# A change to a kernel

A Trainium2 kernel in raw Bass. Each change is traced through the code before it is run; then its result is given, and at the end why.

## The inputs

From the reference program:

~~~python
kernel_name = 'mk_decoder_postln_d1_seqx_r8_f940e2'
~~~

The reference program's inputs, by name, type and shape:

~~~text
x: float32 [16, 128, 256]
fside_S2_0: float32 [128]
ctx_2048: float32 [16, 128, 256]
L0_attn_wq: float32 [256, 256]
L0_attn_wk: float32 [256, 256]
L0_attn_wv: float32 [256, 256]
L0_attn_wo: float32 [256, 256]
L0_attn_fq1_w: float32 [16, 16]
L0_attn_fq1_b: float32 [16]
L0_attn_fq2_w: float32 [16, 16]
L0_attn_fq2_b: float32 [16]
L0_attn_fk1_w: float32 [16, 16]
L0_attn_fk1_b: float32 [16]
L0_attn_fk2_w: float32 [16, 16]
L0_attn_fk2_b: float32 [16]
L0_attn_norm_w: float32 [16]
L0_xattn_k: float32 [16, 256]
L0_ffn_gate_W_packed: int32 [2048, 128]
L0_ffn_gate_scales: float32 [2048, 8]
L0_ffn_up_W_packed: int32 [2048, 128]
L0_ffn_up_scales: float32 [2048, 8]
L0_ffn_down_W_packed: int32 [256, 1024]
L0_ffn_down_scales: float32 [256, 64]
~~~

## The kernel

This version passes the check below. Parts that the changes do not touch are left out, as marked.

~~~python
import concourse.bass as bass
from concourse import mybir
from contextlib import ExitStack
F32 = mybir.dt.float32
F32R = mybir.dt.float32r
I32 = mybir.dt.int32
F16 = mybir.dt.float16
ALU = mybir.AluOpType
ACT = mybir.ActivationFunctionType
AX = mybir.AxisListType
P = 128
B, S, D = 16, 128, 256
H, DK = 16, 16
NB = 4
G = B // NB
T = NB * S
KT = D // P
HT = 8
CH, CI = 16, 8
F = 2048
NT = F // P
# ... lines 22 to 24 left out
NU_S = KT * NB
# ... lines 26 to 28 left out
def count(eng, sem, per_group, g, k):
    value = per_group * g + k
    if isinstance(value, int) and value <= 0:
        return
    eng.wait_ge(sem, value)
def nothing(*_):
    pass
def decoder_layer(nc, x, xT, ctx, ctxT, wq, wk, wvT, woT, fT, bias, skip, toep,
# ... lines 37 to 40 left out
    xT_v = xT.rearrange("(k p) t -> p k t", p=P)
    ctxT_v = ctxT.rearrange("(k p) t -> p k t", p=P)
    with ExitStack() as stack:
        def sb(name, shape, dt=F32):
            return stack.enter_context(nc.sbuf_tensor(name, shape, dt))
        def sem(name):
            return stack.enter_context(nc.semaphore(name))
        fold_hi = sb("fold_hi", [P, 4, KT, D], F32R)
        fold_lo = sb("fold_lo", [P, 4, KT, D], F32R)
# ... lines 50 to 64 left out
        with ExitStack() as early:
            def sbe(name, shape, dt=F32):
                return early.enter_context(nc.sbuf_tensor(name, shape, dt))
            wv_sb = sbe("wv_sb", [P, KT, D])
            xT_sb = sbe("xT_sb", [P, KT, T])
# ... lines 70 to 73 left out
        xT_hi = sb("xT_hi", [P, KT, T], F32R)
        x_sb = sb("x_sb", [P, NB, D])
        ctxT_sb = sb("ctxT_sb", [P, KT, T])
        res_sb = ctxT_sb[:].rearrange("p k (b t) -> p (k b t)", b=NB).rearrange("p (b f) -> p b f", f=D)
        gate_q = sb("gate_q", [P, 2, T])
# ... lines 79 to 81 left out
        qT_sb = sb("qT_sb", [P, KT, T])
        rms_sb = x1T_sb = qT_sb
        kT_sb = sb("kT_sb", [P, KT, T])
# ... lines 85 to 93 left out
        x2_sb = sb("x2_sb", [P, NB, D])
        qbd = sb("qbd", [P, 4, T])
# ... lines 96 to 98 left out
        front_ps = stack.enter_context(nc.psum_tensor("front_bank", [P, 4, T], F32))
        psum = [None] * 4 + [stack.enter_context(nc.psum_tensor(f"bank{i}", [P, T], F32)) for i in range(4, 8)]
        fb = [front_ps[:, i, :] for i in range(4)]
        def o_part(mt):
            return front_ps[:, :, 256 + mt * S:256 + (mt + 1) * S]
        def factor_part(mt):
            return front_ps[:, :, mt * S:(mt + 1) * S]
        def by_seq(tile, mt):
# ... lines 107 to 112 stand in the diff
        ld_fold, ld_wo, ld_factors, ld_small, ld_xT, ld_x, ld_ctxT, ld_ctx, stored = sems(
            "ld_fold", "ld_wo", "ld_factors", "ld_small", "ld_xT", "ld_x", "ld_ctxT", "ld_ctx", "stored")
        ld_w = sems("ld_w_even", "ld_w_odd")
        ld_toep = sems(*[f"ld_toep{i}" for i in range(NTOEP)])
        fold_mm, proj_mm, v_mm, s_mm, o_mm, ms_mm, rT_mm, wo_mm, x1T_mm = sems(
            "fold_mm", "proj_mm", "v_mm", "s_mm", "o_mm", "ms_mm", "rT_mm", "wo_mm", "x1T_mm")
        y_mm, cT_mm, skip_mm, x2T_mm, gate_mm, up_mm, down_mm = sems(
            "y_mm", "cT_mm", "skip_mm", "x2T_mm", "gate_mm", "up_mm", "down_mm")
        foldhi_ready, foldlo_ready, wvhi_ready, wvlo_ready, xhi_ready, xlo_ready = sems(
            "foldhi_ready", "foldlo_ready", "wvhi_ready", "wvlo_ready", "xhi_ready", "xlo_ready")
        q2_ready, v_ready, sq_ready, wide_ready, rT_ready, x1T_ready = sems(
            "q2_ready", "v_ready", "sq_ready", "wide_ready", "rT_ready", "x1T_ready")
        x2hi_ready, gelu_ready, ihi_ready, whi_ready = sems(
            "x2hi_ready", "gelu_ready", "ihi_ready", "whi_ready")
        dve_const, bd_ready, qk_ready, sm_ready, on_ready, z_ready, conv_ready = sems(
            "dve_const", "bd_ready", "qk_ready", "sm_ready", "on_ready", "z_ready", "conv_ready")
        ms_ready, newton_step, rms_ready, half_ready, sk_ready, x2lo_ready, inter_ready, ilo_ready = sems(
            "ms_ready", "newton_step", "rms_ready", "half_ready", "sk_ready", "x2lo_ready", "inter_ready", "ilo_ready")
        shifted, masked, deq_ready, wlo_ready = sems("shifted", "masked", "deq_ready", "wlo_ready")
        y_ready, st_ready, mv_ready, ve_ready, ln_ready = (
            sems(*[f"{n}{i}" for i in (1, 2, 3)]) for n in ("y_ready", "st_ready", "mv_ready", "ve_ready", "ln_ready"))
# ... lines 134 to 144 left out
        x2T_hi = sb("x2T_hi", [P, 2, T], F32R)
# ... lines 146 to 168 left out
        slots[7] = [("factor", 0), pause, pause]
        slots[8] = [("outproj", 0), ("outproj", 1), pause]
        slots[9] = [("norm", 0), pause, ("x1T", 0)]
# ... lines 172 to 174 left out
        last_slots = [[] for _ in range(NT)]
# ... lines 176 to 181 left out
        last_slots[13], last_slots[14], last_slots[15] = join[0:3], join[3:6], [("norm2", 0)]
        def stages(g, s, third):
            now = (last_slots if g == G - 1 else slots)[s]
            cut = ((0, 0, 0, 0), (0, 1, 1, 1), (0, 1, 2, 2), (0, 1, 2, 3), (0, 1, 2, 4), (0, 1, 3, 5))[len(now)]
# ... lines 186 to 192 stand in the diff
        def is_last(g):
            return g == G - 1
# ... lines 195 to 201 stand in the diff
                for _ in range(times):
                    for n in pieces:
                        unpack(n)
                        break
            def run(g, stages):
                for name, k in stages:
                    if name in front:
                        front[name](g, k)
            def slot(prev, g, s, times=(0, 0, 0)):
                for i, part in enumerate((gate, up, down)):
                    beside(times[i])
                    part(prev, s)
                    if g is not None:
                        run(g, stages(g, s, i))
            beside(START)
            turn(None, None, 0, lambda pair: beside(1))
            for s in range(NT):
                for stage in slots[s]:
# ... lines 220 to 226 stand in the diff
                turn(g - 2, g - 1, g)
                for s in range(NT):
                    slot(g - 1, g, s)
            turn(G - 2, G - 1, None)
            for s in range(NT):
                slot(G - 1, None, s)
            finish()
        def spread_waits(eng, g, u):
            mt, b = u // NB, u % NB
            count(eng, qk_ready, 4, g, 2 * mt + 1)
            if u >= 4:
                count(eng, s_mm, NU_S, g, u - 3)
            elif u < 2:
                count(eng, y_mm, 16, g, 0)
                count(eng, conv_ready, 16, g, 0)
            return mt, b
# ... lines 243 to 266 stand in the diff
                sp.dma_start(raw_w[:, u % 2, :], codes[:, c * QC:(c + 1) * QC]).then_inc(ld_w[u % 2], 16)
                src = scales[:, c * QC:(c + 1) * QC].unsqueeze(1).broadcast_to([HT, P // HT, QC])
                sp.dma_start(raw_s[:, u % 2, :], src).then_inc(ld_w[u % 2], 16)
            fetch(0)
# ... lines 271 to 281 stand in the diff
                pair = slice(2 * j, 2 * j + 2)
                at = (G - 1) * NB + 2 * j
                sp.dma_start(out_v[:, at:at + 2, :], res_sb[:, pair]).then_inc(last_stored, 16)
            sp.wait_ge(stored, 16 * (G - 1))
            sp.wait_ge(last_stored, 32)
        @block.gpsimd
        def _(pool):
# ... lines 289 to 295 left out
            masks = ((head_one, HT, DK), (skip_mat, CH, CI))
# ... lines 297 to 313 left out
            def spread(g, u):
                mt, b = spread_waits(pool, g, u)
                nc.gpsimd.tensor_tensor(q_two[:, u % 4, 0:2],
                                        qT_sb[:, mt, b * S:(b + 1) * S].unsqueeze(1).broadcast_to([P, 2, S]),
                                        half_sel[:].unsqueeze(2).broadcast_to([P, 2, S]),
                                        ALU.mult).then_inc(spread_ready[1], 1)
            def score(g, u):
                if u + 2 < NU_S and u % 2:
                    spread(g, u + 2)
            def norm(g, _):
# ... lines 324 to 338 left out
            def products(g, h):
# ... lines 340 to 344 left out
                for kt in range(KT):
# ... lines 346 to 349 left out
                    nc.gpsimd.tensor_tensor(pairs(kv_sb, h % 2)[:, kt], v_i, c_j, ALU.mult).then_inc(kv_ready, 1)
            def turn(done, prev, g, beside=nothing):
                if prev is not None and not is_last(prev):
                    rstd(prev, 1)
                if g is not None:
                    for pair in range(4):
                        beside(pair)
                    spread(g, 1)
                if done is not None:
                    rstd(done, 2)
                    at = done * NB if isinstance(done, int) else pool.snap(done * NB)
                    count(pool, res_ready, NB, done, NB)
                    pool.dma_start(out_v[:, bass.ds(at, NB), :], res_sb).then_inc(stored, 16)
# ... lines 363 to 367 left out
        def _(act):
            def split_x(g):
                for kt in range(KT):
                    count(act, ld_xT, 16, g, 16)
                    nc.scalar.activation(xT_hi[:, kt, :], xT_sb[:, kt, :], ACT.Copy)\
                        .then_inc(xhi_ready, 1)
# ... lines 374 to 378 left out
            for i in range(4):
                if i == 2:
                    split_x(0)
                act.wait_ge(fold_mm, i + 1)
                nc.scalar.activation(fold_hi[:, i].rearrange("p k n -> p (k n)"), fb[i][:, :], ACT.Copy)\
                    .then_inc(foldhi_ready, 1)
            act.wait_ge(ld_wo, 32)
            nc.scalar.activation(wv_hi[:], wv_sb[:], ACT.Copy).then_inc(wvhi_ready, 1)
            act.wait_ge(filled, 6)
            act.wait_ge(bd_ready, 1)
            def unpack(step):
                n = step - 1
                if 0 <= n < NU:
                    m, c = units[n]
                    act.wait_ge(deq_ready, n + 1)
                    nc.scalar.activation(ffn_hi[:, m, :, c * QC:(c + 1) * QC], weight[:, n % 2], ACT.Copy)\
                        .then_inc(whi_ready, 1)
            def proj(g, p):
                is_q = p % 4 == 0
                count(act, proj_mm, 8, g, p + 1)
# ... lines 399 to 405 stand in the diff
                count(act, v_mm, 2, g, j + 1)
# ... lines 407 to 413 stand in the diff
                    last = nc.scalar.activation(q_two[:, u % 4, k], qT_sb[:, mt, b * S:(b + 1) * S],
                                                ACT.Copy, scale=half_sel[:, k:k + 1])
                last.then_inc(spread_ready[0], 1)
            def score(g, u):
# ... lines 418 to 423 stand in the diff
                nc.scalar.activation(by_seq(rms_sb, mt), o_part(mt), ACT.Square).then_inc(sq_ready, 1)
            def wide(g, _):
                count(act, ms_mm, 2, g, 2)
                count(act, rms_ready, 1, g, 1)
                nc.scalar.activation(rms_sb[:].rearrange("p k (n e) -> p (k n) e", e=DK),
                                     inv_rms[:].unsqueeze(2).broadcast_to([P, NB * H, DK]), ACT.Copy)\
                    .then_inc(wide_ready, 1)
            def factor(g, _):
                count(act, rT_mm, 2, g, 2)
                for mt in range(KT):
                    nc.scalar.activation(by_seq(fac_sb, mt), factor_part(mt), ACT.Copy).then_inc(rT_ready, 1)
            def x1T(g, _):
                for j in range(KT):
                    count(act, x1T_mm, 2, g, j + 1)
                    nc.scalar.activation(x1T_sb[:, j, :], fb[2 + j][:, :], ACT.Copy).then_inc(x1T_ready, 1)
# ... lines 439 to 443 left out
                act.dma_start(toep_sb[:, h % NTOEP, :], toep[h]).then_inc(ld_toep[h % NTOEP], 16)
            def conv(g, h):
                if h + NTOEP - 1 < CH:
                    load_filter(g, h + NTOEP - 1)
# ... lines 448 to 456 stand in the diff
                        beside(p // 2)
# ... lines 458 to 466 stand in the diff
                count(act, gate_mm, NT, g, n + 1)
                if n >= 2:
                    count(act, down_mm, NT, g, n - 1)
                nc.scalar.activation(inter[:, n % 2, :], gate_ps[:, :], ACT.Gelu_apprx_tanh).then_inc(gelu_ready, 1)
            def inner_hi(g, n):
                count(act, inter_ready, NT, g, n + 1)
                if n >= 2:
                    count(act, down_mm, NT, g, n - 1)
                nc.scalar.activation(inter_hi[:, n % 2, :], inter[:, n % 2, :], ACT.Copy).then_inc(ihi_ready, 1)
            schedule(act, turn, {"score": score, "squares": squares, "wide": wide, "factor": factor, "x1T": x1T,
                                 "norm": norm, "conv": conv},
                     gelu, inner_hi, nothing, unpack, nothing)
        @block.vector
        def _(dve):
            def split_x(g):
                for kt in range(KT):
                    count(dve, xhi_ready, 2, g, kt + 1)
                    nc.vector.tensor_tensor(xT_lo[:, kt, :], xT_sb[:, kt, :],
                                            xT_hi[:, kt, :].bitcast(F32), ALU.subtract).then_inc(xlo_ready, 1)
# ... lines 486 to 496 left out
            nc.vector.tensor_scalar(b_small[:, 5:6], b_small[:, 1:2], DK ** -0.5, None, ALU.mult).then_inc(bd_ready, 1)
            dve.wait_ge(ld_wo, 32)
            nc.vector.tensor_scalar(wo_sb[:], wo_sb[:], b_small[:, 4:5], None, ALU.mult).then_inc(dve_const, 1)
            for i in range(4):
# ... lines 501 to 503 left out
                nc.vector.tensor_tensor(fold_lo[:, i].rearrange("p k n -> p (k n)"), fb[i][:, :],
                                        fold_hi[:, i].rearrange("p k n -> p (k n)").bitcast(F32), ALU.subtract)\
                    .then_inc(foldlo_ready, 1)
# ... lines 507 to 534 left out
            def proj(g, p):
                mt, is_q = p // 4, p % 4 == 1
                count(dve, proj_mm, 8, g, p + 1)
                count(dve, q2_ready, 4, g, p // 2 + 1)
                if is_q:
# ... lines 540 to 546 stand in the diff
                if u == NU_S:
                    return
                count(dve, s_mm, NU_S, g, u + 1)
                count(dve, o_mm, NU_S, g, u)
                nc.vector.tensor_tensor(sc_sb.rearrange("p (r k) c -> p r k c", k=2),
# ... lines 552 to 557 stand in the diff
                    count(dve, wide_ready, 1, g, 0)
                nc.vector.tensor_scalar(mean_sq[:], fb[0][:, 0:NB * H], 1.0 / DK, RMS_EPS, ALU.mult, ALU.add)\
                    .then_inc(ms_ready, 1)
                count(dve, ms_ready, 1, g, 1)
# ... lines 562 to 575 left out
            def factor(g, _):
# ... lines 577 to 597 left out
            def normalise(g, ln, tile, into):
                for b in range(NB):
                    if b % 2 == 0:
                        count(dve, rstd_ready[ln], 2, g, b // 2 + 1)
                    nc.vector.tensor_scalar(into[:, b, :], tile[:, b, :], mv[:, ln, b, 0:1], ve[:, ln, b:b + 1],
                                            ALU.subtract, ALU.mult).then_inc(ln_ready[ln], 1)
            def outproj(g, j):
# ... lines 605 to 607 left out
                nc.vector.tensor_tensor(both, fb[j][:, :], both, ALU.add).then_inc(y_ready[0], 1)
                count(dve, y_ready[0], 2, g, j + 1)
                stats(g, 0, x_sb, j)
            def norm(g, _):
# ... lines 612 to 615 left out
            def conv_sum(g, h):
                count(dve, y_mm, 16, g, h + 1)
                count(dve, ld_ctxT, 16, g, 16)
                if h >= 2:
                    count(dve, conv_ready, 16, g, h - 1)
                for lt in range(KT):
                    c_i = channels(ctxT_sb, lt, h).unsqueeze(2).broadcast_to([P, NB, CI, CI])
                    last = nc.vector.tensor_tensor(pairs(z_sb, h % 2)[:, lt],
                                                   fb[h % 2][:, :].rearrange("p (k b j i) -> p k b j i", k=KT, b=NB, i=CI)[:, lt],
                                                   c_i, ALU.mult)
                last.then_inc(z_ready, 1)
                count(dve, z_ready, 16, g, h + 1)
                nc.vector.tensor_reduce(conv_sb[:, :, :, h * CI:(h + 1) * CI], pairs(z_sb, h % 2), AX.X, ALU.add)\
                    .then_inc(conv_ready, 1)
            def pair_of(tile, j):
                return tile[:, 2 * j:2 * j + 2].rearrange("p b f -> p (b f)")
            def gated_skip(g, j):
                count(dve, skip_mm, 2, g, j + 1)
                nc.vector.tensor_tensor(pair_of(ctx_sb, j), skip_bank(g, j)[:, :], pair_of(ctx_sb, j), ALU.mult)\
                    .then_inc(sk_ready, 1)
            def add_conv(g, j):
                count(dve, cT_mm, 2, g, j + 1)
                nc.vector.tensor_tensor(pair_of(x_sb, j), fb[2 + j][:, :], pair_of(x_sb, j), ALU.add)\
                    .then_inc(half_ready, 1)
            def add_skip(g, j):
                count(dve, half_ready, 2, g, j + 1)
                count(dve, sk_ready, 2, g, j + 1)
                nc.vector.tensor_tensor(pair_of(x_sb, j), pair_of(x_sb, j), pair_of(ctx_sb, j), ALU.add)\
                    .then_inc(y_ready[1], 1)
# ... lines 645 to 647 left out
            def x2_rest(g, j):
                add_skip(g, j)
                count(dve, y_ready[1], 2, g, j + 1)
                stats(g, 1, x_sb, j)
            def join(g, k):
# ... lines 653 to 657 left out
                elif k == 2:
                    add_conv(g, 0)
                    add_conv(g, 1)
                elif k == 3:
                    x2_rest(g, 0)
                elif k == 4:
                    add_skip(g, 1)
                else:
                    count(dve, y_ready[1], 2, g, 2)
                    stats(g, 1, x_sb, 1)
            def norm2(g, _):
                normalise(g, 1, x_sb, x2_of(g))
            def total(done):
                count(dve, down_mm, NT, done, NT)
                for j in range(2):
                    nc.vector.tensor_tensor(res_sb[:, 2 * j:2 * j + 2].rearrange("p b f -> p (b f)"), down_ps[j][:, :],
                                            x2_of(done)[:, 2 * j:2 * j + 2].rearrange("p b f -> p (b f)"), ALU.add)\
                        .then_inc(y_ready[2], 1)
            def turn(done, prev, g, beside=nothing):
# ... lines 677 to 682 stand in the diff
                    if not isinstance(g, int) or g:
                        split_x(g)
                if done is not None:
                    total(done)
                if prev is not None:
                    x2_half(prev, 0)
                    x2_rest(prev, 0)
                if g is not None:
                    proj(g, 1)
                    beside(0)
                if prev is not None:
                    x2_half(prev, 1)
                if g is not None:
                    proj(g, 3)
                    beside(1)
                if prev is not None:
                    x2_rest(prev, 1)
                if g is not None:
                    proj(g, 5)
                    beside(2)
                if prev is not None:
                    if done is not None:
                        count(dve, y_ready[2], 2, done, 2)
                    normalise(prev, 1, x_sb, x2_sb)
                if g is not None:
                    proj(g, 7)
                    beside(3)
                if done is not None:
                    count(dve, y_ready[2], 2, done, 2)
                    stats(done, 2, res_sb, 0)
                    stats(done, 2, res_sb, 1)
                if prev is not None:
                    split_x2(prev)
                if done is not None:
                    normalise(done, 2, res_sb, res_sb)
            def split_x2(g):
                for w in range(2):
# ... lines 720 to 725 stand in the diff
                count(dve, y_ready[2], 2, done, 2)
                stats(done, 2, res_sb, 0)
                stats(done, 2, res_sb, 1)
                normalise(done, 2, res_sb, res_sb)
            def split(g, n):
                count(dve, ihi_ready, NT, g, n + 1)
                if n >= 2:
                    count(dve, down_mm, NT, g, n - 1)
                nc.vector.tensor_tensor(inter_lo[:, n % 2, :], inter[:, n % 2, :], inter_hi[:, n % 2, :].bitcast(F32),
                                        ALU.subtract).then_inc(ilo_ready, 1)
            def inner(g, n):
                count(dve, up_mm, NT, g, n + 1)
                count(dve, gelu_ready, NT, g, n + 1)
                nc.vector.tensor_tensor(inter[:, n % 2, :], up_ps[:, :], inter[:, n % 2, :], ALU.mult).then_inc(inter_ready, 1)
            def finish():
                g = G - 1
                dve.wait_ge(stored, 16 * g)
                for j in range(2):
                    pair = slice(2 * j, 2 * j + 2)
                    dve.wait_ge(last_mm, j + 1)
                    nc.vector.tensor_tensor(res_sb[:, pair].rearrange("p b f -> p (b f)"), down_ps[j][:, :],
                                            x2_of(g)[:, pair].rearrange("p b f -> p (b f)"), ALU.add)\
                        .then_inc(y_ready[2], 1)
                    dve.wait_ge(y_ready[2], 2 * g + j + 1)
                    for b in (2 * j, 2 * j + 1):
                        nc.vector.bn_stats(st[:, 2, b, :], res_sb[:, b, :]).then_inc(st_ready[2], 1)
                for j in range(2):
                    pair = slice(2 * j, 2 * j + 2)
# ... lines 754 to 756 left out
                    dve.wait_ge(mv_ready[2], NB * g + 2 * j + 2)
                    nc.vector.tensor_scalar(ve[:, 2, pair], mv[:, 2, pair, 1], LN_EPS, None, ALU.add)\
                        .then_inc(ve_ready[2], 1)
                for b in range(NB):
# ... lines 761 to 767 stand in the diff
            pe.wait_ge(ld_fold, 32)
            for i in range(4):
                pe.wait_ge(dve_const, i + 1)
                raw = raw_wq if i < 2 else raw_wk
                for kt in range(KT):
                    for mt in range(KT):
                        at = kt * D + mt * P
                        last = nc.tensor.matmul(fb[i][:, at:at + P], raw[:, mt, kt * P:(kt + 1) * P], f_bd[:, i, :],
                                                start=True, stop=True)
                last.then_inc(fold_mm, 1)
            pe.wait_ge(ld_wo, 32)
            pe.wait_ge(dve_const, 8)
# ... lines 780 to 786 stand in the diff
                nc.tensor.matmul(ps, w_lo, x_hi, start=False, stop=False, skip_group_check=True)
# ... lines 788 to 818 stand in the diff
            def score(g, u):
                if u:
                    v = u - 1
                    mt, b = v // NB, v % NB
                    if v == 0:
                        count(pe, v_ready, 2, g, 2)
                    count(pe, sm_ready, NU_S, g, v + 1)
                    for odd in range(2):
                        for pair in range(4):
                            last = nc.tensor.matmul(
                                front_ps[32 * pair:32 * pair + 32, b, 256 + mt * S:256 + (mt + 1) * S],
                                v_sb[:, b, 4 * mt + pair, DK * odd:DK * odd + 2 * DK],
                                sc_sb[:, 2 * pair + odd, :], start=odd == 0, stop=odd == 1)
                    last.then_inc(o_mm, 1)
                if u < NU_S:
                    mt, b = u // NB, u % NB
                    if u == 0:
                        count(pe, qk_ready, 4, g, 4)
                        count(pe, v_ready, 2, g, 2)
                    count(pe, spread_ready[u % 2], NU_S // 2, g, u // 2 + 1)
                    for r in range(4):
                        rows = slice(32 * r, 32 * r + 32)
                        last = nc.tensor.matmul(front_ps[:, r, 0:2 * P].rearrange("p (k c) -> p k c", c=P),
                                                kT_sb[rows, mt, b * S:(b + 1) * S], q_two[rows, u % 4, 0:2],
                                                start=True, stop=True)
                    last.then_inc(s_mm, 1)
                keep_busy(g, 8 if u < NU_S else 4)
            def sums(g, mt):
                count(pe, sq_ready, 2, g, 2)
                for b in range(NB):
                    at = b * H + mt * HT
# ... lines 850 to 857 stand in the diff
                for mt in range(KT):
                    for b in range(NB):
# ... lines 860 to 866 stand in the diff
                    for kt in range(KT):
                        last = nc.tensor.matmul(fb[j][:, (b % 2) * D:(b % 2 + 1) * D],
# ... lines 869 to 876 stand in the diff
                    for j in range(KT):
                        last = nc.tensor.transpose(fb[2 + j][:, b * S:(b + 1) * S], x_sb[:, b, j * P:(j + 1) * P],
# ... lines 879 to 886 stand in the diff
                    count(pe, z_ready, 16, g, h - 1)
                n = NB * CI * CI
                diag, off = toep_sb[:, h % NTOEP, 0:P], toep_sb[:, h % NTOEP, P:2 * P]
                kv = kv_sb[:, h % 2, :]
                nc.tensor.matmul(fb[h % 2][:, 0:n], diag, kv[:, 0:n], start=True, stop=True)
                nc.tensor.matmul(fb[h % 2][:, n:2 * n], off, kv[:, 0:n], start=True, stop=False)
                count(pe, kv_ready, 32, g, 2 * h + 2)
                nc.tensor.matmul(fb[h % 2][:, n:2 * n], diag, kv[:, n:2 * n], start=False, stop=True).then_inc(y_mm, 1)
# ... lines 895 to 901 stand in the diff
            def conv_back(g):
                count(pe, conv_ready, 16, g, 16)
                for j in range(2):
                    for b in (2 * j, 2 * j + 1):
                        for lt in range(KT):
                            at = (b % 2) * D + lt * P
                            last = nc.tensor.transpose(fb[2 + j][:, at:at + P], conv_sb[:, lt, b, :], ident[:])
                    last.then_inc(cT_mm, 1)
            def join(g, k):
                if k == 0:
                    skips(g)
                elif k == 1:
                    conv_back(g)
            def x2T(g):
# ... lines 916 to 921 stand in the diff
                    count(pe, x2_ready, NB, g, b + 1)
                    for w in range(2):
                        last = nc.tensor.transpose(x2T_ps[w][:, b * S:(b + 1) * S], x2_of(g)[:, b, w::2], ident[:])
                        if b == NB - 1:
                            last.then_inc(x2T_mm, 1)
            def turn(done, prev, g, beside=nothing):
# ... lines 928 to 933 stand in the diff
                if prev is not None:
                    skips(prev)
                    conv_back(prev)
                if g is not None:
                    for p in range(8):
                        proj(g, p)
                    vproj(g, 0)
                if prev is not None:
                    x2T(prev)
                if g is not None:
                    vproj(g, 1)
            def weights_ready(g, n, m):
                if isinstance(g, int) and g == 0 and n % 2 == 0:
                    pe.wait_ge(wlo_ready, 3 * (n // 2) + m)
            def down(g, n, pair_done=None):
                weights_ready(g, n, 3)
                count(pe, ihi_ready, NT, g, n + 1)
                count(pe, ilo_ready, NT, g, n + 1)
                cols = slice(n // 2 * D, (n // 2 + 1) * D)
                for b in range(NB):
                    toks = slice(b * S, (b + 1) * S)
                    last = split_mm(down_ps[b // 2][:, (b % 2) * D:(b % 2 + 1) * D],
# ... lines 956 to 958 left out
                    if pair_done is not None and b % 2:
                        last.then_inc(pair_done, 1)
                if pair_done is None:
                    last.then_inc(down_mm, 1)
            def times_x2(g, n, m, ps, free, done):
# ... lines 964 to 966 left out
                cols = slice(n * P, (n + 1) * P)
                for w in range(2):
# ... lines 969 to 971 left out
                    last = split_mm(ps[:, :], ffn_hi[:, m, w, cols], ffn_lo[:, m, w, cols],
                                    x2T_hi[:, w, :], x2T_lo[:, w, :], w == 0, w == 1)
                last.then_inc(done, 1)
# ... lines 975 to 1028 left out
~~~

## The check

Each version is built for the chip and then run in the instruction-level simulator with its race detector on. The run must end, and the outputs must be finite and agree with the reference within bounds. A version can fail by a data race, a semaphore race, a deadlock, NaN or inf, wrong values, a read of memory that it has not written, or a refusal by the build. The simulator fills memory that was never written with NaN and refuses most reads of bytes that still belong to an earlier tile.

## Change 1, to the kernel above

~~~diff
--- before.py
+++ after.py
@@ -107,6 +107,7 @@
             return tile[:, mt, :].rearrange("p (b t) -> p b t", t=S)
         gate_ps, up_ps = psum[4], psum[5]
         down_ps = psum[6:8]
+        ffn_banks = psum[4:8]
         skip_ps = x2T_ps = psum[4:6]
         def sems(*names):
             return [sem(n) for n in names]
@@ -186,7 +187,7 @@
             return now[cut[third]:cut[third + 1]]
         def with_piece(name, k):
             return name in ("rms", "wide", "factor", "norm") or name == "score" and k < NU_S
-        SECOND = [(0, 1, 0) if 3 <= s <= 9 else (0, 0, 0) for s in range(NT)]
+        SECOND = [(0, 1, 0) if 1 <= s <= 9 else (0, 0, 0) for s in range(NT)]
         START = 1
         FIRST = START + 4 + sum(with_piece(*stage) for slot in slots for stage in slot)
         UNITS_FIRST = FIRST + 2
@@ -195,7 +196,15 @@
         def x2_of(g):
             return x_sb if is_last(g) else x2_sb
         def skip_bank(g, j):
-            return fb[j] if is_last(g) else skip_ps[j]
+            return fb[j] if is_last(g) or g == 0 else skip_ps[j]
+        def ahead(g):
+            return g == 1
+        def proj_bank(g, p):
+            if not ahead(g):
+                return fb[p % 2]
+            return ffn_banks[p] if p < 4 else fb[p - 4]
+        def v_bank(g, j):
+            return fb[j] if ahead(g) else fb[2 + j]
         def schedule(eng, turn, front, gate, up, down, unpack, finish):
             pieces = iter(range(NU + 2))
             def beside(times=1):
@@ -220,7 +229,7 @@
                     run(0, [stage])
                     if with_piece(*stage):
                         beside()
-            turn(None, 0, 1, lambda pair: beside(pair // 2))
+            turn(None, 0, 1)
             for s in range(NT):
                 slot(0, 1, s, SECOND[s])
             for g in range(2, G):
@@ -243,24 +252,22 @@
         block = stack.enter_context(nc.Block())
         @block.sync
         def _(sp):
-            def load_xT(g, tok):
+            def load_xT(g):
                 count(sp, v_mm, 2, g, 0)
-                sp.dma_start(xT_sb[:], xT_v[:, :, bass.ds(tok, T)]).then_inc(ld_xT, 16)
+                count(sp, proj_mm, 8, g, 0)
+                sp.dma_start(xT_sb[:], xT_v[:, :, bass.ds(g * T, T)]).then_inc(ld_xT, 16)
             def load(g):
-                tok, seq = (g * T, g * NB) if isinstance(g, int) else (sp.snap(g * T), sp.snap(g * NB))
-                if not isinstance(g, int) or g:
-                    load_xT(g, tok)
-                if isinstance(g, int):
-                    sp.wait_ge(*((z_ready, 16 * g) if g else (fold_mm, 4)))
-                else:
-                    count(sp, stored, 16, g, -16)
+                tok, seq = g * T, g * NB
+                if g > 1:
+                    load_xT(g)
+                sp.wait_ge(*((fold_mm, 4), (z_ready, 16), (stored, 16 * (g - 1)))[min(g, 2)])
                 sp.dma_start(ctxT_sb[:], ctxT_v[:, :, bass.ds(tok, T)]).then_inc(ld_ctxT, 16)
                 count(sp, x2_ready, NB, g, 0)
                 sp.dma_start(x_sb[:], x_v[:, bass.ds(seq, NB), :]).then_inc(ld_x, 16)
                 sp.dma_start(ctx_sb[:], ctx_v[:, bass.ds(seq, NB), :]).then_inc(ld_ctx, 16)
             sp.dma_start(raw_wq, wq.rearrange("(k p) n -> p k n", p=P)).then_inc(ld_fold, 16)
             sp.dma_start(raw_wk, wk.rearrange("(k p) n -> p k n", p=P)).then_inc(ld_fold, 16)
-            load_xT(0, 0)
+            load_xT(0)
             def fetch(u):
                 m, c = units[u]
                 codes, scales = packed[m]
@@ -271,11 +278,13 @@
             fetch(1)
             load(0)
             for u in range(2, len(units)):
+                if u == START + 4 + NU_S // 2:
+                    load_xT(1)
                 if u == UNITS_FIRST:
                     load(1)
                 sp.wait_ge(deq_ready, u - 1)
                 fetch(u)
-            with sp.Fori(2, G) as g:
+            for g in range(2, G):
                 load(g)
             for j in range(2):
                 sp.wait_ge(res_ready, NB * (G - 1) + 2 * j + 2)
@@ -399,7 +408,7 @@
                 count(act, qk_ready, 4, g, p // 2 - 1)
                 if p < 4:
                     count(act, cT_mm, 2, g, 0)
-                nc.scalar.activation(gate_q[:, (p // 2) % 2, :], fb[0][:, :], ACT.Identity,
+                nc.scalar.activation(gate_q[:, (p // 2) % 2, :], proj_bank(g, p)[:, :], ACT.Identity,
                                      scale=DK ** -0.5 if is_q else 1.0,
                                      bias=b_small[:, 5:6] if is_q else b_small[:, 3:4]).then_inc(q2_ready, 1)
             def vproj(g, j):
@@ -407,7 +416,7 @@
                 count(act, o_mm, NU_S, g, 0)
                 nc.scalar.activation(
                     v_sb[:, 2 * j:2 * j + 2].rearrange("p b t (w e) -> p (b t) w e", e=DK)[:, :, 0:3:2, :],
-                    fb[2 + j][:, :].rearrange("p (n w e) -> p n w e", w=2, e=DK), ACT.Copy).then_inc(v_ready, 1)
+                    v_bank(g, j)[:, :].rearrange("p (n w e) -> p n w e", w=2, e=DK), ACT.Copy).then_inc(v_ready, 1)
             def spread(g, u):
                 mt, b = spread_waits(act, g, u)
                 for k in range(2):
@@ -418,6 +427,10 @@
                 if u + 2 < NU_S and u % 2 == 0:
                     spread(g, u + 2)
             def squares(g, mt):
+                spread_done_and_square(g, mt)
+                if mt == KT - 1 and ahead(g + 1):
+                    split_x(g + 1)
+            def spread_done_and_square(g, mt):
                 count(act, o_mm, NU_S, g, NU_S)
                 count(act, spread_ready[0], NU_S // 2, g, 2 * mt + 2)
                 count(act, spread_ready[1], NU_S // 2, g, 2 * mt + 2)
@@ -448,9 +461,24 @@
             def norm(g, _):
                 for h in range(NTOEP - 1):
                     load_filter(g, h)
+                if ahead(g + 1):
+                    vproj(g + 1, 0)
+                    vproj(g + 1, 1)
+            def round_x2(g):
+                for w in range(2):
+                    count(act, x2T_mm, 2, g, w + 1)
+                    nc.scalar.activation(x2T_hi[:, w, :], x2T_ps[w][:, :], ACT.Copy).then_inc(x2hi_ready, 1)
             def turn(done, prev, g, beside=nothing):
+                if g is not None and ahead(g):
+                    proj(g, 0)
+                    proj(g, 2)
+                    round_x2(prev)
+                    proj(g, 4)
+                    proj(g, 6)
+                    spread(g, 0)
+                    return
                 if g is not None:
-                    if not isinstance(g, int) or g:
+                    if g:
                         split_x(g)
                     for p in range(0, 8, 2):
                         proj(g, p)
@@ -458,9 +486,7 @@
                     spread(g, 0)
                     vproj(g, 0)
                 if prev is not None:
-                    for w in range(2):
-                        count(act, x2T_mm, 2, prev, w + 1)
-                        nc.scalar.activation(x2T_hi[:, w, :], x2T_ps[w][:, :], ACT.Copy).then_inc(x2hi_ready, 1)
+                    round_x2(prev)
                 if g is not None:
                     vproj(g, 1)
             def gelu(g, n):
@@ -540,7 +566,7 @@
                     count(dve, on_ready, 2, g, 0)
                 else:
                     count(dve, skip_mm, 2, g, 0)
-                nc.vector.scalar_tensor_tensor((qT_sb if is_q else kT_sb)[:, mt, :], fb[1][:, :],
+                nc.vector.scalar_tensor_tensor((qT_sb if is_q else kT_sb)[:, mt, :], proj_bank(g, p)[:, :],
                                                b_small[:, 0:1] if is_q else b_small[:, 2:3],
                                                gate_q[:, (p // 2) % 2, :], ALU.add, ALU.mult).then_inc(qk_ready, 1)
             def score(g, u):
@@ -552,6 +578,9 @@
                                         front_ps[:, :, 0:2 * P].rearrange("p r (k c) -> p r k c", c=P),
                                         causal[:].unsqueeze(1).unsqueeze(1).broadcast_to([P, 4, 2, P]), ALU.mult)\
                     .then_inc(sm_ready, 1)
+            def squares(g, mt):
+                if mt == KT - 1 and ahead(g + 1):
+                    split_x(g + 1)
             def rms(g, _):
                 count(dve, ms_mm, 2, g, 2)
                 if not isinstance(g, int) or g:
@@ -677,6 +706,9 @@
                 if prev is not None and is_last(prev):
                     last_turn(done, prev)
                     return
+                if g is not None and ahead(g):
+                    second_turn(prev, g)
+                    return
                 if prev is not None:
                     conv_sum(prev, CH - 1)
                 if g is not None:
@@ -720,6 +752,20 @@
                     count(dve, x2hi_ready, 2, g, w + 1)
                     nc.vector.tensor_tensor(x2T_lo[:, w, :], x2T_ps[w][:, :], x2T_hi[:, w, :].bitcast(F32),
                                             ALU.subtract).then_inc(x2lo_ready, 1)
+            def second_turn(prev, g):
+                conv_sum(prev, CH - 1)
+                gated_skip(prev, 0)
+                gated_skip(prev, 1)
+                add_conv(prev, 0)
+                x2_rest(prev, 0)
+                add_conv(prev, 1)
+                x2_rest(prev, 1)
+                proj(g, 1)
+                normalise(prev, 1, x_sb, x2_sb)
+                proj(g, 3)
+                split_x2(prev)
+                proj(g, 5)
+                proj(g, 7)
             def last_turn(done, prev):
                 split_x2(prev)
                 total(done)
@@ -761,7 +807,7 @@
                     dve.wait_ge(rstd_ready[2], 2 * g + b // 2 + 1)
                     nc.vector.tensor_scalar(res_sb[:, b, :], res_sb[:, b, :], mv[:, 2, b, 0:1], ve[:, 2, b:b + 1],
                                             ALU.subtract, ALU.mult).then_inc(res_ready, 1)
-            schedule(dve, turn, {"score": score, "rms": rms, "factor": factor, "outproj": outproj, "norm": norm,
+            schedule(dve, turn, {"score": score, "squares": squares, "rms": rms, "factor": factor, "outproj": outproj, "norm": norm,
                                  "conv": conv, "join": join, "norm2": norm2}, nothing, inner, split, unpack, finish)
         @block.tensor
         def _(pe):
@@ -780,7 +826,8 @@
             def keep_busy(g, times):
                 if isinstance(g, int) and g == 0:
                     for _ in range(times):
-                        nc.tensor.matmul(down_ps[1][:, :], fold_hi[:, 0, 0, 0:P], xT_hi[:, 0, :],
+                        nc.tensor.matmul(down_ps[1][:, :], fold_hi[:, 0, 0, 0:P],
+                                         fold_hi[:, 0].rearrange("p k n -> p (k n)"),
                                          start=True, stop=True, skip_group_check=True)
             def split_mm(ps, w_hi, w_lo, x_hi, x_lo, start, stop):
                 nc.tensor.matmul(ps, w_hi, x_lo, start=start, stop=False, skip_group_check=True)
@@ -788,31 +835,39 @@
                 return nc.tensor.matmul(ps, w_hi, x_hi, start=False, stop=stop, skip_group_check=True)
             def proj(g, p):
                 mt, is_k, first = p // 4, p % 4 // 2, p % 2
-                if p == 0:
-                    count(pe, z_ready, 16, g, 0)
-                if isinstance(g, int) and g == 0:
-                    pe.wait_ge(foldlo_ready, 2 if p < 2 else 4)
-                if first:
-                    count(pe, qk_ready, 4, g, p // 2)
+                if ahead(g):
+                    if p in (4, 5):
+                        pe.wait_ge(sk_ready, 2 * (g - 1) + p - 3)
+                    elif p > 5:
+                        pe.wait_ge(half_ready, 2 * (g - 1) + p - 5)
                 else:
-                    count(pe, q2_ready, 4, g, p // 2)
+                    if p == 0:
+                        count(pe, z_ready, 16, g, 0)
+                    if g == 0:
+                        pe.wait_ge(foldlo_ready, 2 if p < 2 else 4)
+                    if first:
+                        count(pe, qk_ready, 4, g, p // 2)
+                    else:
+                        count(pe, q2_ready, 4, g, p // 2)
                 i = 2 * is_k + (0 if first else 1)
                 cols = slice(mt * P, (mt + 1) * P)
                 for kt in range(KT):
                     if p == 0:
                         count(pe, xlo_ready, 2, g, kt + 1)
-                    last = split_mm(fb[first][:, :], fold_hi[:, i, kt, cols], fold_lo[:, i, kt, cols],
+                    last = split_mm(proj_bank(g, p)[:, :], fold_hi[:, i, kt, cols], fold_lo[:, i, kt, cols],
                                     xT_hi[:, kt, :], xT_lo[:, kt, :], kt == 0, kt == KT - 1)
                 last.then_inc(proj_mm, 1)
             def vproj(g, j):
-                if j == 0:
+                if ahead(g):
+                    pe.wait_ge(y_ready[0], 2 * (g - 1) + j + 1)
+                elif j == 0:
                     count(pe, half_ready, 2, g, 0)
                     if isinstance(g, int) and g == 0:
                         pe.wait_ge(wvlo_ready, 1)
                 for b in (2 * j, 2 * j + 1):
                     for kt in range(KT):
                         toks = slice(b * S, (b + 1) * S)
-                        last = split_mm(fb[2 + j][:, (b % 2) * D:(b % 2 + 1) * D], xT_hi[:, kt, toks],
+                        last = split_mm(v_bank(g, j)[:, (b % 2) * D:(b % 2 + 1) * D], xT_hi[:, kt, toks],
                                         xT_lo[:, kt, toks], wv_hi[:, kt, :], wv_lo[:, kt, :],
                                         kt == 0, kt == KT - 1)
                 last.then_inc(v_mm, 1)
@@ -850,8 +905,9 @@
                     last = nc.tensor.matmul(fb[0][:, at:at + HT], rms_sb[:, mt, b * S:(b + 1) * S], head_sel[:],
                                             start=True, stop=True)
                 last.then_inc(ms_mm, 1)
-                if mt == KT - 1:
-                    keep_busy(g, 15)
+                if mt == KT - 1 and ahead(g + 1):
+                    for p in range(3):
+                        proj(g + 1, p)
             def factor(g, _):
                 count(pe, wide_ready, 1, g, 1)
                 wide = rms_sb[:].rearrange("p k t -> p (k t)")
@@ -860,7 +916,9 @@
                         at = b * D + mt * P
                         last = nc.tensor.transpose(front_ps[:, b, mt * S:(mt + 1) * S], wide[:, at:at + P], ident[:])
                     last.then_inc(rT_mm, 1)
-                keep_busy(g, 8)
+                keep_busy(g, 3)
+                if ahead(g + 1):
+                    proj(g + 1, 3)
             def outproj(g, j):
                 count(pe, on_ready, 2, g, 2)
                 for b in (2 * j, 2 * j + 1):
@@ -869,8 +927,9 @@
                                                 o_sb[:, kt, b * S:(b + 1) * S], wo_sb[:, kt, :],
                                                 start=kt == 0, stop=kt == KT - 1)
                 last.then_inc(wo_mm, 1)
-                if j:
-                    keep_busy(g, 10)
+                if j and ahead(g + 1):
+                    vproj(g + 1, 0)
+                    vproj(g + 1, 1)
             def x1T(g, _):
                 for b in range(NB):
                     count(pe, x1_ready, NB, g, b + 1)
@@ -879,8 +938,9 @@
                                                    ident[:])
                         if b == NB - 1:
                             last.then_inc(x1T_mm, 1)
-                keep_busy(g, 4)
             def conv(g, h):
+                if ahead(g + 1) and h < 2:
+                    pe.wait_ge(v_ready, 2 * g + h + 3)
                 count(pe, ld_toep[h % NTOEP], 16 * CH // NTOEP, g, 16 * (h // NTOEP + 1))
                 count(pe, kv_ready, 32, g, 2 * h + 1)
                 if h >= 2:
@@ -895,7 +955,7 @@
             def skips(g):
                 for j in range(2):
                     count(pe, prod_ready, 2, g, j + 1)
-                    if is_last(g):
+                    if is_last(g) or ahead(g + 1):
                         pe.wait_ge(z_ready, 16 * g + CH - 1 + j)
                     nc.tensor.matmul(skip_bank(g, j)[:, :], skip_mat[:].rearrange("p h i -> p (h i)"), prod_sb[:, j, :],
                                      start=True, stop=True).then_inc(skip_mm, 1)
@@ -916,6 +976,9 @@
                 if is_last(g):
                     pe.wait_ge(gelu_ready, NT * g)
                     pe.wait_ge(inter_ready, NT * g)
+                elif g == 0:
+                    pe.wait_ge(q2_ready, 5)
+                    pe.wait_ge(qk_ready, 5)
                 else:
                     count(pe, sk_ready, 2, g, 2)
                 for b in range(NB):
@@ -928,6 +991,13 @@
                 if prev is not None and is_last(prev):
                     x2T(prev)
                     down(done, NT - 1)
+                    return
+                if g is not None and ahead(g):
+                    skips(prev)
+                    conv_back(prev)
+                    for p in range(4, 8):
+                        proj(g, p)
+                    x2T(prev)
                     return
                 if done is not None:
                     down(done, NT - 1)
~~~

### Trace

1. Hunks in order.
- `ffn_banks = psum[4:8]`: banks 4 to 7 under a new name.
- `SECOND` covers slots 1..9 instead of 3..9.
- `skip_bank`, `ahead`, `proj_bank`, `v_bank`: skips of group 0 use fb[j]; projections of group 1 use banks 4..7 and then fb[0..3]; its v uses fb[0], fb[1].
- `turn(None, 0, 1)` loses its two pieces.
- SP: `load_xT` also waits on proj_mm, load(1) no longer loads xT, `load_xT(1)` is issued at u == 9, and Fori becomes a Python loop.
- ACT: proj and vproj take the bank functions; squares adds split_x(1), norm adds vproj(1,0..1), and turn has a branch for group 1.
- DVE: proj bank, a new `squares`, `second_turn`.
- PE: keep_busy operand and counts, proj and vproj waits, early calls, conv waits on v_ready, skips waits on z_ready, x2T waits on q2_ready and qk_ready, and turn has its own branch.

2. Pieces. Scores give 8, and rms, wide, factor and norm give 4, so FIRST = 1+4+12 = 17. Before: 17+2+7 = 26. After: 17+0+9 = 26. Does PE need weights too early? The two missing pieces arrive in slots 1 and 2, so from slot 2 the number is 19 as before. In slot 0 the FFN needs wlo_ready of at most 3, and about 15 units are done. The count closes. SP blocks at u = UNITS_FIRST = 19 in load(1) with units 0..18 fetched. Slots 1 and 2 use units 17 and 18, and the turn itself now uses none, so there is no cycle.

3. SP. `load_xT(1)` at u = 1+4+4 = 9 waits v_mm 2 and proj_mm 8. By the end of the first turn five pieces (units 0..4) are consumed, and units 0..8 are fetched before `load_xT(1)`, so PE can reach both counts. The tuple gives fold_mm 4, z_ready 16, and stored 16 at g = 2, equal to the old `16*g-16`. At g = 0 the stored entry is only built, not waited on.

4. split_x(1). ACT writes xT_hi in squares(0,1) after ld_xT 32, and that DMA follows v_mm 2 and proj_mm 8. Does PE still read the old xT_hi? keep_busy did, but it now reads `fold_hi[:, 0].rearrange(...)`, 2*256 = 512 columns, F32R as before; fold_hi is complete by foldlo_ready 4. DVE writes xT_lo after xhi_ready 3 and 4. DVE squares precedes rms in program order; rms needs ms_mm 2, which PE issues before proj(1,0). No loop.

5. Could xT_lo be an alias of a buffer live in the front? Its declaration is left out. What prints: split_x carries no alias wait, while gate_q waits cT_mm, q_two waits y_mm and conv_ready, and kT_sb waits skip_mm. ACT's split follows `count(act, o_mm, NU_S, g, NU_S)`, so even score readers are finished. Nothing printed shows a conflict; this rests partly on unseen lines.

6. Early PE writes. proj(1,0..2) write banks 4, 5, 6 after sums(0,1). No FFN runs yet and keep_busy writes only bank 7. proj(1,3) writes bank 7 in factor after `keep_busy(g, 3)`. Does a later keep_busy destroy it? The calls in outproj and x1T are gone, and score calls of group 0 are earlier; score calls of group 1 have g == 1 and do nothing. Closed.

7. v of group 1. PE vproj(1,j) waits y_ready[0] >= j+1, which DVE raises after reading fb[j]. ACT in norm(0) waits v_mm 3 and 4, and o_mm 8 before overwriting v_sb. PE conv(0,0) and conv(0,1) write fb[0] and fb[1] after v_ready 3 and 4. x1T uses fb[2+j], other banks. ACT norm depends only on PE work issued in slot 8, so it cannot block x1T. score(1,0) waits v_ready 4 under its old formula.

8. PE turn, group 0 to 1. skips(0) j=0 waits z_ready 15 (conv 14 used fb[0]), j=1 waits 16 (conv 15 used fb[1]). DVE conv_sum(0,15) comes first in second_turn and needs only y_mm 16 from PE, so both are met. DVE needs nothing later from PE for these.

9. x2T(0) writes banks 4 and 5. Readers there are ACT proj(1,0), the fifth q2_ready, and DVE proj(1,1), the fifth qk_ready. Both waits are `>= 5`. Correct. Cycle check: DVE proj(1,1) needs proj_mm 10 and q2_ready 5; ACT proj(1,0) needs proj_mm 9, qk_ready 3, cT_mm 2. All are produced before x2T. DVE then normalises x2, runs proj(1,3), which needs q2_ready 6 (ACT proj(1,2) needs qk_ready 4), and split_x2, which needs ACT round_x2, which needs x2T_mm. ACT proj(1,4) needs qk_ready 5 and proj(1,6) needs 6, both already raised. DVE proj(1,5), (1,7) need q2_ready 7, 8 and proj_mm 14, 16, met. No cycle.

10. gate_q has two slots: p=4 reuses slot 0 after qk_ready 5, p=6 reuses slot 1 after 6. qT_sb as x1T_sb: DVE proj(1,1) follows y_mm 16 and both gated_skip waits on skip_mm, so the kv and skip products are finished. spread(1,0) waits qk_ready 5, y_mm 16, conv_ready 16; the mt=1 spreads wait for 7, which is proj(1,5). Pool's spread(1,1) has the same waits.

11. FFN of group 0 on banks 6 and 7. down(0,0) waits ihi_ready and ilo_ready. ACT inner_hi follows ACT proj(1,2) and DVE split follows DVE proj(1,3); the Trainium skill gives both queues as strict FIFO. A FIFO alone would not be a data fence, but DVE proj(1,3) waited q2_ready 6, the completion of the ACT read, and down(0,0) itself waits ilo_ready, which DVE split raises after proj(1,3). Banks 4 and 5 are rewritten only after x2T is read; the waits in times_x2 are left out and unchanged, and x2T is PE's own earlier write.

12. score(1,0) writes banks 0..3 columns 0:256 after qk_ready 8, which implies DVE has read fb[1], fb[3] and, through q2_ready 8, ACT has read fb[0], fb[2]. Per the Trainium skill's PSUM page two engines in one bank and quadrant at once collide; each reader and writer pair above is ordered by a semaphore.

13. turn(0, 1, 2) takes the old branches: `proj_bank(2, p)` = fb[p % 2], z_ready 32, v in fb[2+j] after half_ready 4, skip_bank(1, j) = banks 4, 5. The counts stay cumulative, since group 1 still raises 8, 2, 4 and 4. No new allocation.

14. Weighing. No fault is found. The riskiest new access is x2T(0) overwriting banks 4 and 5, which hold early projections; `pe.wait_ge(q2_ready, 5)` and `pe.wait_ge(qk_ready, 5)` close it. The remaining risk is an alias of xT_lo in left-out lines. The forecast is a pass.

Verdict before the run: it passes the check (chance of passing: 83 in 100).

### Result

The version passed the check. It also gave the right result on a Trainium2 chip.

## Why change 1 passed

A near version deadlocked:

~~~text
DeadlockException: Deadlock detected!
simulate(): machine quiescent with 7 timeline(s) still parked — deadlock:
  Core 0: PE waits for DVE, DVE waits for PE.
  Core 0: PE is stuck at I-4394 (EventSemaphore, just before kernel.py:833): sk_ready (Sem158) is 3 and must be >= 4. DVE I-2168 (TensorTensor, kernel.py:663) would add 1, but comes 2 instructions after I-2165, where DVE is stuck; 4 more instructions would add to it.
  Core 0: DVE is stuck at I-2165 (EventSemaphore, just before kernel.py:569): proj_mm (Sem116) is 16 and must be >= 18. PE I-4402 (Matmult, kernel.py:835) would add 1, but comes 7 instructions after I-4394, where PE is stuck; 15 more instructions would add to it.
[cut]
~~~

From that version to this one:

~~~diff
--- before.py
+++ after.py
@@ -843,5 +843,4 @@
                 else:
                     if p == 0:
-                        count(pe, sk_ready, 2, g, 0)
                         count(pe, z_ready, 16, g, 0)
                     if g == 0:
@@ -918,7 +917,7 @@
                         last = nc.tensor.transpose(front_ps[:, b, mt * S:(mt + 1) * S], wide[:, at:at + P], ident[:])
                     last.then_inc(rT_mm, 1)
+                keep_busy(g, 3)
                 if ahead(g + 1):
                     proj(g + 1, 3)
-                keep_busy(g, 3)
             def outproj(g, j):
                 count(pe, on_ready, 2, g, 2)
@@ -940,5 +939,4 @@
                         if b == NB - 1:
                             last.then_inc(x1T_mm, 1)
-                keep_busy(g, 4)
             def conv(g, h):
                 if ahead(g + 1) and h < 2:
~~~

The delicate place is what PE waits for before `proj(2, 0)` overwrites fb[0]. DVE's ordinary turn reaches `proj(g, 1)` before `x2_half(prev, 1)`. PE may therefore ask only for work DVE finishes before `proj(g, 1)`. The passing line `count(pe, z_ready, 16, g, 0)` asks for z_ready 32, and `conv_sum(prev, CH - 1)` raises it early in that turn. It is enough for the bank, because `skip_bank(1, j)` is in banks 4 and 5, so fb[0] was last read by conv sums.

The near version also had `count(pe, sk_ready, 2, g, 0)`, which at g = 2 asks for 4. The message shows sk_ready at 3 on PE, while DVE waits for proj_mm 18 and sees 16. 18 is 8*2 + 1 + 1, the wait of DVE `proj(2, 1)`. PE would raise it only after the sk_ready wait, and DVE would raise the fourth sk_ready (likely the second `gated_skip` of group 1, inside the left-out body of `x2_half`) only after `proj(2, 1)`. That is a closed cycle. The other lines of that diff concern a separate fault, which the message does not report: in the near version `keep_busy(g, 3)` in factor and `keep_busy(g, 4)` in x1T came after `proj(1, 3)` and wrote `down_ps[1]`, which is bank 7 and `ffn_banks[3]`, before DVE read that projection.

The deciding rule, from the code and confirmed by the message, is that a wait may not ask for an increment queued behind something it holds back. Group 1 escapes the cycle: the removed wait stood in the `else` of `if ahead(g)`, and for group 1's own sk_ready waits `second_turn` does both gated skips before `proj(g, 1)`.

The trace in hindsight. Steps 8, 9 and 13 decided it: the first two follow both engines through the new turn, and step 13 reads group 2's first wait as z_ready 32 with v after half_ready 4. Step 6 matters as well: it checks that no keep_busy writes bank 7 after `proj(1, 3)`, which the near version got wrong. Step 13 checks banks and counts but does not place those waits against DVE's order in the ordinary turn, which is where the near version hung. Step 5 (aliases of xT_lo) rested on left-out lines, step 2's "about 15 units" was an estimate, and step 11 left the waits in `times_x2` unseen. The simulator pass and the correct chip result make a harmful alias of xT_lo unlikely for this build.

To carry over. When projections are moved across groups and a wait is added to guard a reused bank, place the awaited increment in the other engine's program for each kind of turn, and check that it does not sit behind a wait on the work being guarded.
